# A change to a kernel

A Trainium2 kernel in raw Bass. Each change is traced through the code before it is run; then its result is given, and at the end why.

## The inputs

From the reference program:

~~~python
kernel_name = 'mk_gps_d2_gnn_r16_f355c3'
~~~

The reference program's inputs, by name, type and shape:

~~~text
x: float32 [625, 768]
src: int32 [10000]
dst: int32 [10000]
edge_type_3: int32 [10000]
node_type_3: int32 [625]
L0_gnn_node_emb: float32 [3, 128]
L0_gnn_w_rel1: float32 [3, 896, 896]
L0_gnn_w_root1: float32 [896, 896]
L0_gnn_b1: float32 [896]
L0_gnn_w_rel2: float32 [3, 896, 768]
L0_gnn_w_root2: float32 [896, 768]
L0_gnn_b2: float32 [768]
L0_gnn_w_rel3: float32 [3, 768, 768]
L0_gnn_w_root3: float32 [768, 768]
L0_gnn_b3: float32 [768]
L0_mix_W_qkv: float32 [768, 2304]
L0_mix_b_qkv: float32 [2304]
L0_mix_W_proj: float32 [768, 768]
L0_mix_b_proj: float32 [768]
L0_mix_random_features: float32 [256, 64]
L0_ffn_w_fc: float32 [192, 768]
L0_ffn_b_fc: float32 [192]
L0_ffn_w_proj: float32 [768, 192]
L0_ffn_b_proj: float32 [768]
L0_ffn_alpha_e: float32 [3]
L0_ffn_alpha_r: float32 [3]
L1_gnn_W: float32 [768, 768]
L1_gnn_b: float32 [768]
L1_mix_W_qkv: float32 [768, 2304]
L1_mix_W_proj: float32 [768, 768]
L1_mix_b_proj: float32 [768]
L1_mix_gamma: float32 [768]
L1_mix_beta: float32 [768]
L1_mix_random_features: float32 [256, 64]
L1_ffn_Wg_s: float32 [1, 768, 1536]
L1_ffn_Wu_s: float32 [1, 768, 1536]
L1_ffn_Wd_s: float32 [1, 1536, 768]
L1_ffn_Wg_r: float32 [8, 768, 1536]
L1_ffn_Wu_r: float32 [8, 768, 1536]
L1_ffn_Wd_r: float32 [8, 1536, 768]
L1_ffn_W_router: float32 [768, 8]
L1_ffn_expert_bias: float32 [8]
~~~

## The kernel

This version passes the check below. Parts that the changes do not touch are left out, as marked.

~~~python
from contextlib import ExitStack
import numpy as np
import concourse.bass as bass
from concourse import mybir
F32 = mybir.dt.float32
F32R = mybir.dt.float32r
BF16 = mybir.dt.bfloat16
F16 = mybir.dt.float16
I32 = mybir.dt.int32
U32 = mybir.dt.uint32
ALU = mybir.AluOpType
ACT = mybir.ActivationFunctionType
AX = mybir.AxisListType
P = 128
NODES = 625
TT = (NODES + P - 1) // P
TS = [min(P, NODES - P * t) for t in range(TT)]
HN = 314
NT = 2 * HN
# ... lines 20 to 24 left out
EDGES = 10000
EP = 125
ET = EDGES // EP
RELS = 3
# ... lines 29 to 35 left out
EXPERTS = 8
# ... lines 37 to 64 left out
def stream_splits(pool, st):
    for n, (kt, cols, _) in enumerate(st.chunks):
# ... lines 67 to 72 left out
        pool.tensor_tensor(hi, raw, st.one.broadcast_to([P, size]), ALU.mult).then_inc(st.hi_done, 1)
# ... lines 74 to 82 left out
def split_product_wide(pe, bank_pair, lhs, rhs, first, last):
    for i, (a, b) in enumerate(((0, 0), (0, 1), (1, 0))):
        for h in range(2):
            mm = pe.matmul(bank_pair[:, h, 0:HN], lhs[a], rhs(b, h),
# ... lines 87 to 102 left out
        bank = k.banks[2 * (t % 2) + j // 4]
        mm = pe.transpose(bank[:, (j % 4) * P:(j % 4) * P + ts], src[0:ts, j * P:(j + 1) * P], k.ident[0:ts, 0:ts])
    return mm
def to_feature_major_act(act, k, dst, t, turned, hi_done):
    act.wait_ge(turned, t + 1)
    for b, (j0, j1) in enumerate(((0, 4), (4, KD))):
        src = k.banks[2 * (t % 2) + b][:, 0:(j1 - j0) * P].rearrange("p (j n) -> p j n", n=P)[:, :, 0:TS[t]]
        act.activation(dst[:, j0:j1, 0, t * P:t * P + TS[t]], src, ACT.Copy).then_inc(hi_done, 1)
# ... lines 111 to 114 left out
        ins = dve.tensor_tensor(dst[:, j0:j1, 1, t * P:t * P + TS[t]], src,
                                dst[:, j0:j1, 0, t * P:t * P + TS[t]].bitcast(F32), ALU.subtract)
# ... lines 117 to 124 left out
def phase_norm(k, name, load_x=False, keep=False):
    with ExitStack() as ctx:
# ... lines 127 to 138 left out
        def _(pool):
            k.clear_last(pool)
            if load_x:
# ... lines 142 to 144 left out
                pool.affine_select(out=k.ident[:], in_=k.ident[:], compare_op=ALU.not_equal, fill=1.0, base=0,
                                   pattern=[[-1, P]], channel_multiplier=1).then_inc(s["consts"], 1)
        @block.vector
        def _(dve):
# ... lines 149 to 157 left out
            for t in range(TT):
# ... lines 159 to 161 left out
                dve.tensor_scalar(xn[0:ts, t % slots, :], k.x[0:ts, t, :], k.mv[0:ts, t, 0:1], k.rstd[0:ts, t:t + 1],
                                  ALU.subtract, ALU.mult).then_inc(s["xn_ready"], 1)
# ... lines 164 to 185 left out
def rsqrt_of_ve(dve, link, k, s):
# ... lines 187 to 189 left out
    link(dve.tensor_tensor(k.tmp5[:], k.rstd[:], k.rstd[:], ALU.mult))
    link(dve.tensor_tensor(k.tmp5[:], k.tmp5[:], k.ve[:], ALU.mult))
    link(dve.tensor_scalar(k.tmp5[:], k.tmp5[:], -0.5, 1.5, ALU.mult, ALU.add))
    link(dve.tensor_tensor(k.rstd[:], k.rstd[:], k.tmp5[:], ALU.mult))
def phase_attend(k, name, second, w_qkv, b_qkv, rf):
# ... lines 195 to 199 left out
    KV_SCALE = 1.0 / MF if second else 1.0 / (DH * MF)
    with ExitStack() as ctx:
# ... lines 202 to 248 left out
        def _(pe):
# ... lines 250 to 265 left out
            def project_qk(p):
# ... lines 267 to 269 left out
                for a in range(2):
# ... lines 271 to 275 left out
                    for j in range(KD):
                        mm = split_product_wide(pe, k.pair[2 - a], [w[:, j, a * P:(a + 1) * P] for w in wh],
                                                lambda b, h: k.xt[:, j, b, h * HN:(h + 1) * HN], j == 0, j == KD - 1)
# ... lines 279 to 294 left out
            def features_q(p):
                for m in range(4):
# ... lines 297 to 303 left out
                    pair = k.pair[0] if m % 2 == 0 else k.pair[3]
                    mm = split_product_wide(pe, pair, [rfbd[:, a, m * P:(m + 1) * P] for a in range(2)],
                                            lambda b, h: qk[:, 0, b, h * HN:(h + 1) * HN], True, not second)
                    if second:
                        for a in range(2):
                            for h in range(2):
                                mm = pe.matmul(pair[:, h, 0:HN], nh[:, m * P:(m + 1) * P],
                                               sq[:, 0, a, h * HN:(h + 1) * HN], start=False, stop=(a == 1))
# ... lines 312 to 345 left out
        def _(act):
            def high(dst, src, after, at_least, done):
                act.wait_ge(after, at_least)
                act.activation(dst, src, ACT.Copy).then_inc(done, 1)
# ... lines 350 to 364 left out
            for p in range(PAIRS):
# ... lines 366 to 377 left out
                for m in range(4):
# ... lines 379 to 386 left out
                    pair = k.pair[0] if m % 2 == 0 else k.pair[3]
                    f = pf[:, m % 2, :]
                    act.activation(halves(f), pair[:, :, 0:HN], FUNC).then_inc(s["pq_f"], 1)
# ... lines 390 to 395 left out
                act.activation(kvf[:], kvb[:, 0:4 * VW].rearrange("p (m v) -> p m v", v=VW), ACT.Copy,
                               scale=KV_SCALE).then_inc(s["kv_f"], 1)
# ... lines 398 to 400 left out
                if not second:
                    for t in range(TT):
                        act.wait_ge(s["at_mm"], p * TT + t + 1)
                        act.activation(a_sb[0:TS[t], t, p * P:(p + 1) * P].rearrange("p (h d) -> p h d", d=DH),
                                       k.banks[t % 2][0:TS[t], 0:2 * VW].rearrange("p (h d) -> p h d", d=VW)[:, :, 0:DH],
                                       ACT.Copy).then_inc(s["at_out"], 1)
        @block.vector
        def _(dve):
# ... lines 409 to 444 left out
            def qk_parts(p):
                for a in range(2):
# ... lines 447 to 450 left out
                    src = k.pair[2 - a][:, :, 0:HN]
                    if second:
# ... lines 453 to 456 left out
                        dve.tensor_tensor(sqf[:], qkf[:, a, :], qkf[:, a, :], ALU.mult).then_inc(s["sq_f"], 1)
# ... lines 458 to 466 left out
            for p in range(PAIRS):
# ... lines 468 to 479 left out
                if second:
                    for t in range(TT):
# ... lines 482 to 486 left out
                        for hd in range(2):
                            ins = dve.tensor_scalar(a_sb[0:ts, t, (2 * p + hd) * DH:(2 * p + hd + 1) * DH],
                                                    o[:, hd, 0:DH], den[0:ts, 1, hd:hd + 1], None, ALU.mult)
                        ins.then_inc(s["at_out"], 1)
                        dve.wait_ge(s["at_out"], p * TT + t + 1)
def phase_project(k, name, second, w_proj, b_proj, x_src, gamma=None, beta=None):
    chunks = [one_chunk(w_proj, 256, c * 256) for c in range(3)]
    with ExitStack() as ctx:
# ... lines 495 to 547 left out
        def _(dve):
# ... lines 549 to 554 left out
            if second:
                for t in range(TT):
                    ins = dve.tensor_scalar(y_sb[0:TS[t], t, :], k.x[0:TS[t], t, :], k.mv[0:TS[t], t, 0:1],
                                            k.rstd[0:TS[t], t:t + 1], ALU.subtract, ALU.mult)
                link(ins)
            for t in range(TT):
                ins = dve.tensor_tensor(y_all[0:TS[t], t, :], y_all[0:TS[t], t, :], bp[0:TS[t], :], ALU.add)
            link(ins)
            for i in range(3 * TT):
                c, t = i // TT, i % TT
                y = y_all[0:TS[t], t, c * 256:(c + 1) * 256]
                dve.wait_ge(s["proj_mm"], i + 1)
                dve.tensor_tensor(y, k.banks[4 + i % 2][0:TS[t], 0:256], y, ALU.add).then_inc(s["proj_out"], 1)
            if second:
                dve.wait_ge(s["proj_out"], 3 * TT)
                norm_stats(dve, link, k, y_sb, k.mv)
                rsqrt_of_var(dve, link, k, s)
                for op in range(4):
                    for t in range(TT):
                        ts = TS[t]
                        y = y_sb[0:ts, t, :]
                        if op == 0:
                            ins = dve.tensor_scalar(y, y, k.mv[0:ts, t, 0:1], k.rstd[0:ts, t:t + 1], ALU.subtract, ALU.mult)
                        elif op == 3:
                            ins = dve.tensor_tensor(k.x[0:ts, t, :], k.x[0:ts, t, :], y, ALU.add)
                        else:
                            ins = dve.tensor_tensor(y, y, gb[0:ts, op - 1, :], ALU.mult if op == 1 else ALU.add)
# ... lines 582 to 587 stand in the diff
        c0 = s * NT
        while c0 < (s + 1) * NT:
            c1 = min((s + 1) * NT, (c0 // 512 + 1) * 512)
            pieces.append((s, c0, c1, c0 // 512 not in seen))
            seen.add(c0 // 512)
            c0 = c1
    return pieces
def phase_counts(k, src, dst, edge_type, node_emb, node_type):
    flat = k.psum[:].rearrange("p b n -> p (b n)")
    with ExitStack() as ctx:
# ... lines 598 to 606 stand in the diff
        ones_f = k.sb("ones_f", [P, P], F32)
        ones = k.sb("ones_r", [P, P], F32R)
        pos = k.sb("count_pos", [P, NT], F32)
        cnt = k.sb("count_rel", [P, NT], F32)
        emb_sb = k.sb("node_emb", [RELS, EMB], F32)
        type_i = k.sb("type_i", [RELS, NODES], I32)
        type_f = k.sb("type_f", [RELS, NODES], F32)
        own = k.sb("own_type", [RELS, 1], F32)
# ... lines 615 to 621 stand in the diff
        def _(sp):
            for i, e in enumerate((src, dst, edge_type)):
                sp.dma_start(edges_i[:, i, :], e.rearrange("(p j) -> p j", p=EP)).then_inc(s["loaded"], 16)
            sp.dma_start(emb_sb[:], node_emb).then_inc(s["emb_loaded"], 16)
            for r in range(RELS):
                sp.dma_start(type_i[r:r + 1, :], node_type.rearrange("(a n) -> a n", a=1)).then_inc(s["emb_loaded"], 16)
            sp.wait_ge(s["total_made"], 2)
            sp.dma_start(k.total_dram, total[:].rearrange("p t n -> p (t n)")).then_inc(s["saved"], 16)
            sp.wait_ge(s["saved"], 16)
        @block.gpsimd
        def _(pool):
            k.clear_last(pool)
            pool.iota(iota_i[:], [[1, SW]], base=0, channel_multiplier=0).then_inc(s["iota_made"], 1)
            pool.iota(own[:], [[0, 1]], base=0, channel_multiplier=1,
                      allow_small_or_imprecise_dtypes=True).then_inc(s["own_made"], 1)
        @block.vector
        def _(dve):
            link = Link(dve, s["chain"])
            dve.memset(ones_f[:], 1.0).then_inc(s["ones_made"], 1)
            link(dve.memset(onehot[:], 0.0))
            dve.wait_ge(s["iota_made"], 1)
# ... lines 643 to 664 stand in the diff
                link(dve.tensor_scalar(halves(pos[:]), sums, 0.0, None, ALU.is_gt))
                link(dve.tensor_scalar(halves(cnt[:]), sums, 1.0, None, ALU.max))
                link(dve.reciprocal(cnt[:], cnt[:]))
                link(dve.tensor_tensor(k.inv[:, r, :], cnt[:], pos[:], ALU.mult))
            dve.tensor_tensor(total[:], k.C[:, 0, :, :].bitcast(F32), k.C[:, 1, :, :].bitcast(F32), ALU.add).then_inc(s["total_made"], 1)
            dve.wait_ge(s["total_made"], 1)
            dve.tensor_tensor(total[:], total[:], k.C[:, 2, :, :].bitcast(F32), ALU.add).then_inc(s["total_made"], 1)
            dve.wait_ge(s["emb_loaded"], 64)
            link(dve.tensor_copy(type_f[:], type_i[:]))
            dve.wait_ge(s["own_made"], 1)
            dve.tensor_scalar(onehot[:, 0:NODES], type_f[:], own[:, 0:1], None, ALU.is_equal).then_inc(s["emb_made"], 1)
            dve.wait_ge(s["emb_hi"], 1)
            dve.tensor_tensor(halves(k.et[:, 0, 1, :]), k.pair[3][:, :, 0:HN], halves(k.et[:, 0, 0, :].bitcast(F32)),
                              ALU.subtract)
        @block.scalar
# ... lines 680 to 689 stand in the diff
        def _(pe):
            def count(u, seq, first, last):
                pe.wait_ge(s["hot"], seq + 1)
                for t, c0, c1, opens in pieces:
                    mm = pe.matmul(flat[:, c0:c1], src_hot[:, u, t * P:(t + 1) * P],
# ... lines 695 to 703 stand in the diff
                    for u in range(UNROLL):
# ... lines 705 to 712 stand in the diff
                        mm = pe.matmul(k.pair[r][:, h, 0:HN], ones[:], k.C[:, r, t, h * HN:(h + 1) * HN],
                                       start=(t == 0), stop=(t == TT - 1))
                mm.then_inc(s["sum_mm"], 1)
            pe.wait_ge(s["emb_made"], 1)
            for h in range(2):
                mm = pe.matmul(k.pair[3][:, h, 0:HN], emb_sb[:], onehot[:, h * HN:(h + 1) * HN], start=True, stop=True)
            mm.then_inc(s["emb_ready"], 1)
def phase_rgcn(k, name, h_in, h_out, w_rel, w_root, bias):
    d_in, d_out = w_root.shape
    kt, mt = d_in // P, d_out // P
    cuts = [(c, min(256, d_out - c)) for c in range(0, d_out, 256)]
    chunks = [(kt, w, [(0, w, weight_view(m)[:, :, c:c + w])])
              for c, w in cuts for m in (w_rel[0], w_rel[1], w_rel[2], w_root)]
    with ExitStack() as ctx:
        k.begin(ctx)
        st = Stream(k, f"{name}_w", chunks, kt * 256, 2, 2)
        y = k.sb(f"{name}_y", [P, 2, TT, 2, 256], F32R)
        room = k.a[:].rearrange("p t d -> p (t d)")
        acc = room[:, RELS * NT:(RELS + 2) * NT].rearrange("p (m n) -> p m n", m=2)
        part = room[:, (RELS + 2) * NT:(RELS + 3) * NT]
        b = k.sb(f"{name}_b", [P, mt], F32)
        s = signals(k, name, (
# ... lines 735 to 737 left out
        y_at = {(c, r): RELS * c + r for c in range(len(cuts)) for r in range(RELS)}
# ... lines 739 to 743 left out
        for c in range(len(cuts)):
            for r in range(RELS):
# ... lines 746 to 749 left out
        def _(sp):
            sp.dma_start(b[:], bias.rearrange("(m p) -> p m", p=P), allow_slow_non_contiguous=True).then_inc(s["small"], 16)
# ... lines 752 to 757 left out
        def _(pe):
            for kind, c, r in jobs:
# ... lines 760 to 773 left out
                for m in range(w // P):
                    i = g_at[c, r] + m
                    pair = k.pair[2 + i % 2]
                    if i >= 2:
                        pe.wait_ge(s["g_read"], i - 1)
                    if kind == "G":
                        v = y_at[c, r]
                        pe.wait_ge(s["y_lo"], TT * (v + 1))
                        for t in range(TT):
                            for a in range(2):
                                for h in range(2):
                                    mm = pe.matmul(pair[:, h, 0:HN], y[0:TS[t], v % 2, t, a, m * P:(m + 1) * P],
                                                   k.C[0:TS[t], r, t, h * HN:(h + 1) * HN],
                                                   start=(t == 0 and a == 0), stop=(t == TT - 1 and a == 1))
                    else:
                        pe.wait_ge(st.lo_done, 4 * c + 4)
                        wh = st.views(4 * c + 3)
                        for j in range(kt):
                            mm = split_product_wide(pe, pair, [v[:, j, m * P:(m + 1) * P] for v in wh],
                                                    lambda b_, h: h_in(j)[:, b_, h * HN:(h + 1) * HN], j == 0, j == kt - 1)
                    mm.then_inc(s["g_mm"], 1)
        @block.scalar
        def _(act):
            for kind, c, r in jobs:
                w = cuts[c][1]
                if kind == "Y":
                    v = y_at[c, r]
                    if v >= 2:
                        pc, pr = divmod(v - 2, RELS)
                        act.wait_ge(s["g_mm"], g_at[pc, pr] + cuts[pc][1] // P)
                    for t in range(TT):
                        i = TT * v + t
                        act.wait_ge(s["y_mm"], i + 1)
                        act.activation(y[0:TS[t], v % 2, t, 0, 0:w], k.banks[i % 3][0:TS[t], 0:w], ACT.Copy).then_inc(s["y_hi"], 1)
                elif kind == "G" and r == 2:
                    for m in range(w // P):
                        i = 2 * c + m
                        act.wait_ge(s["h_f"], i + 1)
                        act.activation(h_out(i)[:, 0, :], acc[:, m, :], ACT.Copy).then_inc(s["h_hi"], 1)
        @block.vector
        def _(dve):
            link = Link(dve, s["chain"])
            dve.wait_ge(s["small"], 16)
            for kind, c, r in jobs:
# ... lines 818 to 826 left out
                for m in range(w // P):
                    i = g_at[c, r] + m
                    src = k.pair[2 + i % 2][:, :, 0:HN]
                    sum_ = acc[:, m, :]
                    dve.wait_ge(s["g_mm"], i + 1)
                    if kind == "G" and r == 0:
                        if c > 0:
                            dve.wait_ge(s["h_lo"], 2 * (c - 1) + m + 1)
                        dve.tensor_tensor(halves(sum_), src, halves(k.inv[:, r, :]), ALU.mult).then_inc(s["g_read"], 1)
                        dve.wait_ge(s["g_read"], i + 1)
                    elif kind == "G":
                        dve.tensor_tensor(halves(part), src, halves(k.inv[:, r, :]), ALU.mult).then_inc(s["g_read"], 1)
# ... lines 839 to 888 left out
def phase_save(k, name):
    with ExitStack() as ctx:
        k.begin(ctx)
        saved = k.sem(f"{name}_saved")
# ... lines 893 to 898 left out
        def _(sp):
            for t in range(TT):
                sp.dma_start(k.x_dram[t * P:t * P + TS[t], :], k.x[0:TS[t], t, :]).then_inc(saved, 16)
            sp.wait_ge(saved, 16 * TT)
def gnn_block(k, I):
    with ExitStack() as ctx:
        k.enter(ctx)
        k.et = k.sb("et_sb", [P, 1, 2, NT], F32R)
        k.C = k.sb("counts", [P, RELS, TT, NT], F32R)
        k.inv = k.a[:].rearrange("p t d -> p (t d)")[:, 0:RELS * NT].rearrange("p (r n) -> p r n", r=RELS)
        k.total_dram = k.nc.dram_tensor("count_total_dram", (P, TT * NT), F32).ap()
        phase_counts(k, I["src"], I["dst"], I["edge_type_3"], I["L0_gnn_node_emb"], I["node_type_3"])
# ... lines 911 to 914 left out
        phase_rgcn(k, "g1", first, second, I["L0_gnn_w_rel1"], I["L0_gnn_w_root1"], I["L0_gnn_b1"])
        phase_rgcn(k, "g2", second, first, I["L0_gnn_w_rel2"], I["L0_gnn_w_root2"], I["L0_gnn_b2"])
        phase_rgcn(k, "g3", first, second, I["L0_gnn_w_rel3"], I["L0_gnn_w_root3"], I["L0_gnn_b3"])
# ... lines 918 to 921 left out
GELU_C = float(np.sqrt(2.0 / np.pi))
def phase_ffn(k, name, w_fc, b_fc, w_proj, b_proj, alpha_e, alpha_r):
    with ExitStack() as ctx:
# ... lines 925 to 958 left out
        def _(dve):
# ... lines 960 to 962 left out
            link(dve.tensor_reduce(sum_r[:], al[:, 3:6], AX.X, ALU.add))
            link(dve.tensor_scalar(coef[:], al[:, 0:3], sum_r[:, 0:1], None, ALU.mult))
            link(dve.tensor_tensor(coef[:, 1:2], coef[:, 1:2], coef[:, 2:3], ALU.add))
            link(dve.tensor_tensor(coef[:, 0:1], coef[:, 0:1], coef[:, 1:2], ALU.add))
            for i, (c0, c1) in enumerate(spans):
                dve.tensor_scalar(bp[:, c0:c1], bp[:, c0:c1], coef[:, i:i + 1], None, ALU.mult)
                ins = dve.tensor_scalar(fc[:, :, c0:c1], fc[:, :, c0:c1], coef[0:HP, i:i + 1], None, ALU.mult)
            link(ins)
            link(dve.tensor_scalar(bf[:], bf[:], coef[0:HP, 0:1], None, ALU.mult))
# ... lines 972 to 979 left out
            for g in range(2):
                w = w1f[:, g, :]
                link(dve.tensor_copy(w.rearrange("p (b n) -> p b n", b=2), pr_t[g]))
                for i, (c0, c1) in enumerate(spans):
                    ins = dve.tensor_scalar(w[:, c0:c1], w[:, c0:c1], coef[0:HP, i:i + 1], None, ALU.mult)
# ... lines 985 to 988 left out
            for g in range(2):
                dve.wait_ge(s["h_mm"], g + 1)
                link(dve.tensor_scalar(halves(hf[:, g, :]), k.pair[g][0:HP, :, 0:HN], bf[:, g:g + 1], None, ALU.add))
                link(dve.tensor_tensor(g1[:, g, :], hf[:, g, :], hf[:, g, :], ALU.mult))
                link(dve.tensor_scalar(g1[:, g, :], g1[:, g, :], 0.044715, 1.0, ALU.mult, ALU.add))
                dve.tensor_tensor(g1[:, g, :], g1[:, g, :], hf[:, g, :], ALU.mult).then_inc(s["g_in"], 1)
            for g in range(2):
                dve.wait_ge(s["g_tanh"], g + 1)
                link(dve.tensor_scalar(g2[:, g, :], g2[:, g, :], 0.5, 0.5, ALU.mult, ALU.add))
                dve.tensor_tensor(hf[:, g, :], hf[:, g, :], g2[:, g, :], ALU.mult).then_inc(s["h_f"], 1)
# ... lines 999 to 1007 left out
        def _(act):
            act.wait_ge(s["w_f"], 1)
            act.activation(w0[:, 0, :, :], w0f[:], ACT.Copy).then_inc(s["w_hi"], 1)
            act.activation(w1[:, 0, :, :], w1f[:], ACT.Copy).then_inc(s["w_hi"], 1)
            for g in range(2):
                act.wait_ge(s["g_in"], g + 1)
                act.activation(g2[:, g, :], g1[:, g, :], ACT.Tanh, scale=GELU_C).then_inc(s["g_tanh"], 1)
            for g in range(2):
                act.wait_ge(s["h_f"], g + 1)
                act.activation(h[:, g, 0, :], hf[:, g, :], ACT.Copy).then_inc(s["h_hi"], 1)
        @block.tensor
        def _(pe):
# ... lines 1020 to 1030 left out
            for g in range(2):
                for j in range(KD):
                    mm = split_product_wide(pe, k.pair[g][0:HP], [w0[:, a, j, g * HP:(g + 1) * HP] for a in range(2)],
                                            lambda b, hh: k.xt[:, j, b, hh * HN:(hh + 1) * HN], j == 0, j == KD - 1)
# ... lines 1035 to 1045 left out
def phase_gcn(k, name, w, bias):
    chunks = [one_chunk(w, 256, c * 256) for c in range(3)]
    with ExitStack() as ctx:
        k.begin(ctx)
        st = Stream(k, f"{name}_w", chunks, WE_MIX, 2, 3)
        total = k.sb(f"{name}_total", [P, TT, NT], F32)
        adj = k.sb(f"{name}_adj", [P, TT, NT], F32R)
        ones = k.sb(f"{name}_ones", [P, 2], F32)
# ... lines 1054 to 1062 left out
        def _(sp):
            sp.dma_start(total[:].rearrange("p t n -> p (t n)"), k.total_dram).then_inc(s["loaded"], 16)
            sp.dma_start(bp[:], bias.partition_broadcast(P)).then_inc(s["loaded"], 16)
# ... lines 1066 to 1071 left out
        def _(dve):
            link = Link(dve, s["chain"])
            link(dve.memset(ones[:], 1.0))
            dve.wait_ge(s["loaded"], 32)
            for t in range(TT):
                ts = TS[t]
                ins = dve.tensor_tensor(total[0:ts, t, t * P:t * P + ts], total[0:ts, t, t * P:t * P + ts],
# ... lines 1079 to 1094 left out
            for i in range(3 * TT):
# ... lines 1096 to 1099 left out
                dve.tensor_scalar(yf[0:TS[t], i % 2, :], k.banks[i % 2][0:TS[t], 0:256], k.rstd[0:TS[t], t:t + 1], None,
                                  ALU.mult).then_inc(s["y_f"], 1)
# ... lines 1102 to 1104 left out
            for i in range(2 * TT):
# ... lines 1106 to 1108 left out
                dve.scalar_tensor_tensor(x, k.banks[2 + i % 2][0:TS[t], 0:384], k.rstd[0:TS[t], t:t + 1], x,
                                         ALU.mult, ALU.add).then_inc(s["o_read"], 1)
        @block.scalar
        def _(act):
            act.wait_ge(s["looped"], 1)
            act.activation(adj[:], total[:], ACT.Copy).then_inc(s["adj_made"], 1)
            act.wait_ge(s["var_ready"], 1)
            act.activation(k.root[:], k.ve[:], ACT.Sqrt).then_inc(s["root_ready"], 1)
            for i in range(3 * TT):
                c, t = divmod(i, TT)
                act.wait_ge(s["y_f"], i + 1)
                act.activation(y[0:TS[t], t, 0, c * 256:(c + 1) * 256], yf[0:TS[t], i % 2, :], ACT.Copy).then_inc(s["y_hi"], 1)
        @block.tensor
        def _(pe):
            pe.wait_ge(s["looped"], 1)
            for t in range(TT):
                for u in range(TT):
                    mm = pe.matmul(k.banks[7][0:TS[t], 2 * t:2 * t + 2], total[0:TS[u], u, t * P:t * P + TS[t]],
                                   ones[0:TS[u], :], start=(u == 0), stop=(u == TT - 1))
# ... lines 1128 to 1156 left out
JC = JOBS + 1
# ... lines 1158 to 1160 left out
def phase_router(k, name, w_router, bias):
    with ExitStack() as ctx:
# ... lines 1163 to 1170 left out
        iota_i = k.sb(f"{name}_iota_i", [P, CAP], I32)
        iota = k.sb(f"{name}_iota", [P, EXPERTS], F32)
        slot_i = k.sb(f"{name}_slot_i", [P, len(ST)], I32)
        hot = k.sb(f"{name}_hot", [P, TT, 4, EXPERTS], F32)
# ... lines 1175 to 1180 left out
        ones = k.sb(f"{name}_ones", [P, P], BF16)
        weight = k.sb(f"{name}_weight", [P, TT, JC], F32)
        over = k.sb(f"{name}_over", [P, EXPERTS], F32)
        before = k.sb(f"{name}_before", [P, EXPERTS + 1], F32)
# ... lines 1185 to 1194 left out
        def _(sp):
            sp.dma_start(wf[:], weight_view(w_router)).then_inc(s["loaded"], 16)
            sp.dma_start(b[:], bias.partition_broadcast(P)).then_inc(s["loaded"], 16)
        @block.gpsimd
        def _(pool):
# ... lines 1200 to 1204 left out
            pool.affine_select(out=k.later[:], in_=k.later[:], compare_op=ALU.is_gt, fill=0.0, base=0,
                               pattern=[[-P, TT], [1, NT]], channel_multiplier=-1).then_inc(s["later_made"], 1)
            pool.wait_ge(s["later_made"], 2)
            pool.affine_select(out=k.later[:], in_=k.later[:], compare_op=ALU.not_equal, fill=MARK, base=0,
                               pattern=[[-P, TT], [1, NT]], channel_multiplier=-1).then_inc(s["later_made"], 1)
        @block.scalar
        def _(act):
            act.wait_ge(s["loaded"], 32)
            act.activation(w[:, 0, :, :], wf[:], ACT.Copy).then_inc(s["w_hi"], 1)
# ... lines 1214 to 1216 left out
            act.activation(k.job_w[:, :, :, 0], weight[:], ACT.Copy).then_inc(s["weight_hi"], 1)
        @block.tensor
        def _(pe):
# ... lines 1220 to 1232 left out
            for u in range(TT):
                mm = pe.matmul(k.banks[2][:, 0:EXPERTS], ones[0:TS[u], :], selb[0:TS[u], u, :],
# ... lines 1235 to 1237 left out
        def _(dve):
            link = Link(dve, s["chain"])
            dve.memset(logits[:], 0.0)
            dve.memset(ones[:], 1.0)
            dve.memset(weight[:], 0.0)
# ... lines 1243 to 1267 left out
            for t in range(TT):
                for r in range(2):
                    ins = dve.tensor_scalar(hot[:, t, r, :], iota[:], at_f[:, t, r:r + 1], None, ALU.is_equal)
            link(ins)
            link(dve.tensor_tensor(sel[:], hot[:, :, 0, :], hot[:, :, 1, :], ALU.add))
# ... lines 1273 to 1277 left out
            link(dve.tensor_tensor(wt[:, 1, :], ex[:], wt[:, 0, :], ALU.mult))
            for t in range(TT):
                for r in range(2):
                    ins = dve.tensor_scalar(hot[:, t, 2 + r, :], hot[:, t, r, :], wt[:, r, t:t + 1], None, ALU.mult)
            link(ins)
            link(dve.tensor_tensor(weight[:, :, 0:EXPERTS], hot[:, :, 2, :], hot[:, :, 3, :], ALU.add))
# ... lines 1284 to 1287 left out
            link(dve.tensor_scalar(over[:], k.banks[2][:, 0:EXPERTS], float(CAP), None, ALU.is_gt))
            for e in range(EXPERTS):
                link(dve.tensor_tensor(before[:, e + 1:e + 2], before[:, e:e + 1], over[:, e:e + 1], ALU.add))
            for q in range(OVER):
                j = EXPERTS + q
                link(dve.tensor_scalar(which[:, q, :], before[:, 0:EXPERTS], float(q), None, ALU.is_equal))
                link(dve.tensor_tensor(which[:, q, :], which[:, q, :], over[:], ALU.mult))
                dve.tensor_tensor(prod[:, 0, 0, :], which[:, q, :], iota[:], ALU.mult)
                for i, src in enumerate((k.job_rank[:, :, 0:EXPERTS], weight[:, :, 0:EXPERTS], sel[:])):
                    ins = dve.tensor_tensor(prod[:, 1 + i, :, :], src,
                                            which[:, q:q + 1, :].broadcast_to([P, TT, EXPERTS]), ALU.mult)
                link(ins)
                dve.tensor_reduce(expert_f[:, j:j + 1], prod[:, 0, 0, :], AX.X, ALU.add)
                for i, dst in enumerate((k.job_rank[:, :, j], weight[:, :, j], seen[:])):
                    ins = dve.tensor_reduce(dst, prod[:, 1 + i, :, :], AX.X, ALU.add)
                link(ins)
                link(dve.tensor_copy(k.job_sel[:, :, j], seen[:]))
            dve.tensor_scalar(k.job_rank[:, :, EXPERTS:JOBS], k.job_rank[:, :, EXPERTS:JOBS], -float(CAP), None, ALU.add)
            dve.memset(k.job_off[:, EXPERTS:JOBS], -float(CAP))
            dve.tensor_copy(k.job_expert[:], expert_f[:])
            link(dve.tensor_scalar(count_f[:], before[:, EXPERTS:EXPERTS + 1], float(EXPERTS), None, ALU.add))
            dve.tensor_copy(k.job_count[:], count_f[:]).then_inc(s["weight_made"], 1)
            dve.wait_ge(s["weight_hi"], 1)
            dve.tensor_tensor(k.job_w[:, :, :, 1], weight[:], k.job_w[:, :, :, 0].bitcast(F32), ALU.subtract)
GC = 384
FT = D // P
def phase_shared_expert(k, name, wg, wu, wd):
    RAW, SPL = 3, 4
    CH = 6
    with ExitStack() as ctx:
# ... lines 1318 to 1348 left out
        def _(pool):
            k.clear_last(pool)
            def unit(half, n, first):
                for i in range(CH):
# ... lines 1353 to 1356 left out
                    pool.tensor_tensor(whi[:, spl, :], raw[:, slot, :], k.one[:].broadcast_to([P, WE_MOE]), ALU.mult)\
# ... lines 1358 to 1362 left out
        def banks_of(half, f):
            q = (f + half) % 2
            return k.pair[2 * q], k.pair[2 * q + 1]
# ... lines 1366 to 1368 left out
        def _(pe):
# ... lines 1370 to 1372 left out
            def unit(half, n, first):
                for c in range(2):
                    for f in range(3 * c, 3 * c + 3):
# ... lines 1376 to 1383 left out
                        for g, pair in ((0, pg), (1, pu)):
# ... lines 1385 to 1387 left out
                            for j in range(KD):
                                mm = split_product_wide(pe, pair, [w[:, j, m * P:(m + 1) * P] for w in wh],
                                                        lambda b, h: k.xt[:, j, b, h * HN:(h + 1) * HN],
# ... lines 1391 to 1434 left out
        def _(act):
            def unit(half, n, first):
                for f in range(FT):
# ... lines 1438 to 1440 left out
                    act.activation(halves(act_g[:, f % 2, :]), banks_of(half, f)[0][:, :, 0:HN], ACT.Silu).then_inc(s["silu"], 1)
# ... lines 1442 to 1444 left out
                    act.activation(ht[:, f, 0, :], hf[:, f % 2, :], ACT.Copy).then_inc(s["h_hi"], 1)
            run(act, unit)
        @block.vector
        def _(dve):
            def unit(half, n, first):
                def low(f):
# ... lines 1451 to 1453 left out
                for f in range(FT):
# ... lines 1455 to 1458 left out
                    dve.tensor_tensor(halves(hf[:, f % 2, :]), banks_of(half, f)[1][:, :, 0:HN],
                                      halves(act_g[:, f % 2, :]), ALU.mult).then_inc(s["hf"], 1)
                    low(f)
# ... lines 1462 to 1479 left out
def phase_routed_experts(k, name, wg, wu, wd):
    with ExitStack() as ctx:
# ... lines 1482 to 1492 left out
        flat = k.xt[:].rearrange("p j a n -> p (j a n)")
        at = [0, KD * 2 * CAP, KD * 2 * CAP + len(ST) * NT, KD * 2 * CAP + len(ST) * NT + TT * CAP]
        xg = flat[:, at[0]:at[1]].rearrange("p (j a n) -> p j a n", j=KD, a=2)
        to_node = flat[:, at[1]:at[2]].rearrange("p (i n) -> p i n", n=NT)
        to_slot = flat[:, at[2]:at[3]].rearrange("p (t n) -> p t n", n=CAP)
# ... lines 1498 to 1509 left out
        def run(eng, body):
            count = eng.value_load(k.job_count[0:1, 0:1], min_val=EXPERTS, max_val=JOBS)
            body(0, True)
            with eng.Fori(1, count) as j:
# ... lines 1514 to 1523 left out
        def _(sp):
            def body(j, first):
                e = sp.value_load(k.job_expert[0:1, bass.ds(j, 1)], min_val=0, max_val=EXPERTS - 1)
                g, u, d = [v[bass.ds(e, 1)].rearrange("a (q p) f -> p (a q) f", p=P) for v in (wg, wu, wd)]
# ... lines 1528 to 1555 left out
        def _(act):
            def weights_high(j, i, first):
# ... lines 1558 to 1561 left out
                act.activation(whi[:, slot, :], raw[:, slot, :], ACT.Copy).then_inc(s["hi_done"], 1)
            def gather_high(n):
                for q in range(KD):
                    act.wait_ge(s["aux_mm"], n + (q + 1))
                    act.activation(xg[:, q, 0, :], aux_bank(AUX_AT["gather"] + q)[:, 0:CAP], ACT.Copy)\
                        .then_inc(s["aux_hi"], 1)
            def body(j, first):
                for i in range(NC):
# ... lines 1570 to 1572 left out
                    if is_hidden(i):
# ... lines 1574 to 1582 left out
                        act.activation(ht[:, r, 0, :], hf[:, f % 2, :], ACT.Copy).then_inc(s["h_hi"], 1)
                    elif half == 1:
# ... lines 1585 to 1588 left out
                        act.activation(y_hl[:, c, 0, :, :], yf[:], ACT.Copy).then_inc(s["y_hi"], 1)
                gather_high(j * AUX + (KD + AUX_AT["gather"]))
            for t in range(TT):
                act.activation(xn[0:TS[t], t, 0, :], k.a[0:TS[t], t, :], ACT.Copy).then_inc(s["split_hi"], 1)
            count = act.value_load(k.job_count[0:1, 0:1], min_val=EXPERTS, max_val=JOBS)
# ... lines 1594 to 1597 left out
            with act.Fori(1, count) as j:
# ... lines 1599 to 1602 left out
        def _(dve):
            link = Link(dve, s["chain"])
            def make_slots(j):
                for t in range(TT):
                    ins = dve.tensor_scalar(to_slot[0:TS[t], t, :], k.iota_slot[0:TS[t], :],
                                            k.job_rank[0:TS[t], t, bass.ds(j, 1)], None, ALU.is_equal)
                ins.then_inc(s["slot_made"], 1)
            def make_sel(j):
                dve.tensor_copy(sel_b[:], k.job_sel[:, :, bass.ds(j, 1)].broadcast_to([P, TT, P])).then_inc(s["sel_made"], 1)
# ... lines 1612 to 1622 left out
            def body(j, first):
                for i in range(NC):
                    half, r = divmod(i, HC)
                    if is_hidden(i):
# ... lines 1627 to 1631 left out
                        dve.tensor_tensor(hf[:, f % 2, :], k.banks[2 * (f % 2) + 1][:, 0:CAP], act_g[:, f % 2, :],
                                          ALU.mult).then_inc(s["hf"], 1)
# ... lines 1634 to 1636 left out
                        if f == 4:
                            dve.wait_ge(s["aux_mm"], j * AUX + (KD + 1))
                            for m in range(len(ST)):
                                dve.tensor_scalar(halves(to_node[0:ST[m], m, :]), k.pair[3][0:ST[m], :, 0:HN],
                                                  k.job_off[0:ST[m], bass.ds(j, 1)], k.slot_id[0:ST[m], m:m + 1],
                                                  ALU.add, ALU.is_equal).then_inc(s["mapped"], 1)
# ... lines 1643 to 1658 left out
                    for m in range(len(ST)):
# ... lines 1660 to 1662 left out
                        if half == 0:
                            if m == 0 and c == 0:
                                dve.wait_ge(s["aux_read"], j * AUX + (KD + 1))
                            dve.tensor_scalar(y0[0:ST[m], c, m, :], o, w_slot[0:ST[m], m:m + 1], None,
                                              ALU.mult).then_inc(s["y_read"], 1)
                        else:
# ... lines 1669 to 1672 left out
                            dve.scalar_tensor_tensor(yf[0:ST[m], m, :], o, w_slot[0:ST[m], m:m + 1],
                                                     y0[0:ST[m], c, m, :], ALU.mult, ALU.add).then_inc(s["y_read"], 1)
# ... lines 1675 to 1694 left out
        def _(pe):
# ... lines 1696 to 1705 left out
            def map_nodes(j):
                pe.wait_ge(s["aux_read"], j * AUX + KD)
                pe.wait_ge(s["sel_made"], j + 1)
                for t in range(TT):
                    for h in range(2):
                        pe.matmul(k.pair[3][:, h, 0:HN], sel_b[0:TS[t], t, :], k.later[0:TS[t], t, h * HN:(h + 1) * HN],
                                  start=(t == 0), stop=(t == TT - 1))
                for m in range(len(ST)):
                    for t in range(TT):
                        mm = pe.matmul(k.banks[6][0:ST[m], 400 + 2 * m:402 + 2 * m],
                                       to_slot[0:TS[t], t, m * P:m * P + ST[m]],
                                       k.job_w[0:TS[t], t, bass.ds(j, 1), :].rearrange("p a w -> p (a w)"),
# ... lines 1718 to 1770 left out
def experts_block(k, I):
    with ExitStack() as ctx:
# ... lines 1773 to 1779 left out
        k.job_expert = k.sb("job_expert", [P, JC], I32)
        k.job_count = k.sb("job_count", [P, 1], I32)
        k.slot_id = k.sb("slot_id", [P, len(ST)], F32)
        k.iota_slot = k.sb("iota_slot", [P, CAP], F32)
        k.later = k.sb("later", [P, TT, NT], BF16)
        phase_router(k, "ro", I["L1_ffn_W_router"], I["L1_ffn_expert_bias"])
        phase_shared_expert(k, "se", I["L1_ffn_Wg_s"], I["L1_ffn_Wu_s"], I["L1_ffn_Wd_s"])
        phase_routed_experts(k, "re", I["L1_ffn_Wg_r"], I["L1_ffn_Wu_r"], I["L1_ffn_Wd_r"])
SEM_SETS = (range(100, 160), range(160, 220))
class Kit:
    def __init__(self, nc, ctx):
        self.nc, self.outer, self.inner = nc, ctx, ctx
        self.phase, self.taken = 0, 0
    def enter(self, ctx):
        self.inner = ctx
    def begin(self, ctx):
        self.inner = ctx
        self.phase += 1
        self.taken = 0
    def sb(self, name, shape, dt):
        return self.inner.enter_context(self.nc.sbuf_tensor(name, shape, dt))
    def sem(self, name):
        num = SEM_SETS[self.phase % 2][self.taken]
        self.taken += 1
        return self.inner.enter_context(self.nc.semaphore(name, num=num))
# ... lines 1805 to 1811 stand in the diff
        psum = ctx.enter_context(nc.psum_tensor("psum", [P, 8, 512], F32))
        k.psum = psum
        k.banks = [psum[:, b, :] for b in range(8)]
        k.pair = [psum[:, 2 * b:2 * b + 2, :] for b in range(4)]
        k.x = k.sb("x_sb", [P, TT, D], F32)
        k.a = k.sb("a_sb", [P, TT, D], F32)
        k.xt = k.sb("xt_sb", [P, KD, 2, NT], F32R)
        k.ident = k.sb("ident", [P, P], F32)
        k.one = k.sb("one", [P, 1], F32)
        k.bn = k.sb("bn", [P, TT, 2, 6], F32)
        k.mv = k.sb("mv", [P, TT, 2], F32)
        k.ve = k.sb("ve", [P, TT], F32)
        k.root = k.sb("root", [P, TT], F32)
        k.rstd = k.sb("rstd", [P, TT], F32)
        k.tmp5 = k.sb("tmp5", [P, TT], F32)
        def first_norm():
            phase_norm(k, "n0", load_x=True)
        steps = [first_norm,
                 lambda: (phase_attend(k, "m0", False, I["L0_mix_W_qkv"], I["L0_mix_b_qkv"], I["L0_mix_random_features"]),
                          phase_project(k, "p0", False, I["L0_mix_W_proj"], I["L0_mix_b_proj"], I["x"])),
                 lambda: gnn_block(k, I),
                 lambda: (phase_norm(k, "n1"),
                          phase_ffn(k, "f0", I["L0_ffn_w_fc"], I["L0_ffn_b_fc"], I["L0_ffn_w_proj"], I["L0_ffn_b_proj"],
                                    I["L0_ffn_alpha_e"], I["L0_ffn_alpha_r"])),
                 lambda: (phase_norm(k, "n2"),
                          phase_save(k, "save"),
                          phase_attend(k, "m1", True, I["L1_mix_W_qkv"], None, I["L1_mix_random_features"]),
                          phase_project(k, "p1", True, I["L1_mix_W_proj"], I["L1_mix_b_proj"], k.x_dram,
                                        I["L1_mix_gamma"], I["L1_mix_beta"])),
                 lambda: phase_gcn(k, "gc", I["L1_gnn_W"], I["L1_gnn_b"]),
                 lambda: experts_block(k, I),
                 ]
        for step in steps[:stop]:
            step()
        k.begin(ctx)
        stored = k.sem("stored")
        block = ctx.enter_context(nc.Block())
        @block.sync
        def _(sp):
            for t in range(TT):
                sp.dma_start(out[t * P:t * P + TS[t], :], k.x[0:TS[t], t, :]).then_inc(stored, 16)
            sp.wait_ge(stored, 16 * TT)
def kernel(**inputs):
# ... lines 1855 to 1865 left out
    build(nc, args, out)
    r = _run(nc, [arrays], core_ids=[0])
    return r.results[0]["out_0"]
~~~

## The check

Each version is built for the chip and then run in the instruction-level simulator with its race detector on. The run must end, and the outputs must be finite and agree with the reference within bounds. A version can fail by a data race, a semaphore race, a deadlock, NaN or inf, wrong values, a read of memory that it has not written, or a refusal by the build. The simulator fills memory that was never written with NaN and refuses most reads of bytes that still belong to an earlier tile.

## Change 1, to the kernel above

~~~diff
--- before.py
+++ after.py
@@ -582,6 +582,8 @@
                     link(ins)
 UNROLL = 4
 SW = TT * P
+BASE = 256
+TO_INT = 1.5 * 2 ** 23
 def count_pieces():
     pieces, seen = [], set()
     for s in range(TT):
@@ -598,9 +600,16 @@
         k.begin(ctx)
         edges_i = k.sb("edges_i", [EP, 3, ET], I32)
         edges_f = k.sb("edges_f", [EP, 3, ET], F32)
-        of_rel = k.sb("of_rel", [EP, RELS, ET], F32)
+        over = k.sb("count_over", [P, 2], F32R)
         iota_i = k.sb("iota_i", [P, SW], I32)
         iota = k.sb("iota", [P, SW], F16)
+        weight = k.sb("edge_weight", [EP, 1 + RELS, ET], F32)
+        rounds = k.sb("count_rounds", [P, 1], I32)
+        checks = k.sb("count_checks", [P, 4], F32)
+        shift = k.sb("digit_shift", [P, 1], F32)
+        quot = k.sb("digit_quot", [P, 2, NT], F32)
+        upper = k.sb("digit_upper", [P, 2, NT], F32)
+        quot2 = k.sb("digit_quot2", [P, 2, NT], F32)
         src_hot = k.sb("src_hot", [EP, UNROLL, SW], BF16)
         dst_hot = k.sb("dst_hot", [EP, UNROLL, NT], BF16)
         total = k.sb("count_total", [P, TT, NT], F32)
@@ -615,7 +624,8 @@
         onehot = k.sb("type_onehot", [RELS, NT], F32)
         s = signals(k, "c", (
             "loaded", "iota_made", "chain", "hot", "tile_mm", "copied", "ones_made", "sum_mm", "sum_read",
-            "total_made", "saved", "emb_loaded", "own_made", "emb_made", "emb_ready", "emb_hi"))
+            "total_made", "saved", "quot", "upper", "low", "quot2",
+            "over_made", "shift_made", "top_digit", "all_copied", "check_mm", "rounds_made", "emb_loaded", "own_made", "emb_made", "emb_ready", "emb_hi"))
         block = ctx.enter_context(k.nc.Block())
         pieces = count_pieces()
         @block.sync
@@ -643,22 +653,59 @@
             dve.tensor_copy(iota[:], iota_i[:])
             dve.wait_ge(s["loaded"], 48)
             link(dve.tensor_copy(edges_f[:], edges_i[:]))
+            dve.memset(shift[:], -(BASE / 2 - 1) / BASE).then_inc(s["shift_made"], 1)
             for r in range(RELS):
-                link(dve.tensor_scalar(of_rel[:, r, :], edges_f[:, 2, :], float(r), None, ALU.is_equal))
+                ins = dve.tensor_scalar(weight[:, 1 + r, :], edges_f[:, 2, :], float(r), None, ALU.is_equal)
+                link(ins)
+            link(dve.scalar_tensor_tensor(weight[:, 0, :], weight[:, 2, :], float(BASE), weight[:, 1, :], ALU.mult, ALU.add))
+            link(dve.scalar_tensor_tensor(weight[:, 0, :], weight[:, 3, :], float(BASE ** 2), weight[:, 0, :],
+                                          ALU.mult, ALU.add))
             by_slot = edges_f[:].rearrange("e f (g u) -> e f u g", u=UNROLL)
-            rel_by_slot = of_rel[:].rearrange("e r (g u) -> e r u g", u=UNROLL)
+            weight_by_slot = weight[:].rearrange("e r (g u) -> e u (r g)", u=UNROLL)
             def one_hots(r, g, u, seq, wait):
                 if wait:
                     dve.wait_ge(s["tile_mm"], seq - UNROLL + 1)
                 dve.tensor_scalar(src_hot[:, u, :], iota[0:EP, :], by_slot[:, 0, u, bass.ds(g, 1)], None, ALU.is_equal)
                 dve.tensor_scalar(dst_hot[:, u, :], iota[0:EP, 0:NT], by_slot[:, 1, u, bass.ds(g, 1)],
-                                  rel_by_slot[:, r, u, bass.ds(g, 1)], ALU.is_equal, ALU.mult).then_inc(s["hot"], 1)
-            for r in range(RELS):
+                                  weight_by_slot[:, u, bass.ds(r * (ET // UNROLL) + g, 1)], ALU.is_equal, ALU.mult).then_inc(s["hot"], 1)
+            def all_one_hots(r, wait):
                 for u in range(UNROLL):
-                    one_hots(r, 0, u, r * ET + u, r > 0)
+                    one_hots(r, 0, u, r * ET + u, wait)
                 with dve.Fori(1, ET // UNROLL) as g:
                     for u in range(UNROLL):
                         one_hots(r, g, u, g * UNROLL + (r * ET + u), True)
+            all_one_hots(0, False)
+            for t in range(TT):
+                up = upper[:, t % 2, :]
+                dve.wait_ge(s["quot"], t + 1)
+                if t >= 2:
+                    dve.wait_ge(s["quot2"], t - 1)
+                dve.tensor_scalar(up, quot[:, t % 2, :], TO_INT, -TO_INT, ALU.add, ALU.add).then_inc(s["upper"], 1)
+                dve.wait_ge(s["upper"], t + 1)
+                dve.scalar_tensor_tensor(k.C[:, 0, t, :], up, -float(BASE), total[:, t, :],
+                                         ALU.mult, ALU.add).then_inc(s["low"], 1)
+                dve.wait_ge(s["quot2"], t + 1)
+                dve.tensor_scalar(k.C[:, 2, t, :], quot2[:, t % 2, :], TO_INT, -TO_INT, ALU.add, ALU.add)\
+                    .then_inc(s["top_digit"], 1)
+                dve.wait_ge(s["top_digit"], t + 1)
+                dve.scalar_tensor_tensor(k.C[:, 1, t, :], k.C[:, 2, t, :].bitcast(F32), -float(BASE), up,
+                                         ALU.mult, ALU.add).then_inc(s["copied"], 1)
+            dve.wait_ge(s["copied"], TT)
+            link(dve.tensor_reduce(checks[:, 0:1], k.C[:, 2, :, :].bitcast(F32).rearrange("p t n -> p (t n)"),
+                                   AX.X, ALU.max))
+            dve.tensor_scalar(over[:], checks[:, 0:1].broadcast_to([P, 2]), float(BASE), None, ALU.is_ge)\
+                .then_inc(s["over_made"], 1)
+            dve.wait_ge(s["check_mm"], 1)
+            dve.tensor_copy(checks[:, 1:2], k.banks[7][:, 0:1])
+            link(dve.tensor_reduce(checks[:, 2:3], k.pair[0][:, :, 0:HN], AX.XY, ALU.add))
+            link(dve.tensor_scalar(checks[:, 2:3], checks[:, 2:3], float(EDGES), None, ALU.not_equal))
+            link(dve.tensor_tensor(checks[:, 2:3], checks[:, 1:2], checks[:, 2:3], ALU.add))
+            link(dve.tensor_scalar(checks[:, 3:4], checks[:, 2:3], 0.5, float(RELS), ALU.is_gt, ALU.mult))
+            dve.tensor_copy(rounds[:], checks[:, 3:4]).then_inc(s["rounds_made"], 1)
+            dve.wait_ge(s["rounds_made"], 1)
+            again = dve.value_load(rounds[0:1, 0:1], min_val=0, max_val=RELS)
+            with dve.Fori(0, again) as r:
+                all_one_hots(r + 1, True)
             for r in range(RELS):
                 dve.wait_ge(s["sum_mm"], r + 1)
                 sums = k.pair[r][:, :, 0:HN]
@@ -680,10 +727,32 @@
         def _(act):
             act.wait_ge(s["ones_made"], 1)
             act.activation(ones[:], ones_f[:], ACT.Copy).then_inc(s["ones_made"], 1)
-            for r in range(RELS):
-                act.wait_ge(s["tile_mm"], ET * (r + 1))
+            act.wait_ge(s["shift_made"], 1)
+            act.wait_ge(s["tile_mm"], ET)
+            def second_quotient(t):
+                act.wait_ge(s["upper"], t + 1)
+                if t >= 2:
+                    act.wait_ge(s["top_digit"], t - 1)
+                act.activation(quot2[:, t % 2, :], upper[:, t % 2, :], ACT.Identity, bias=shift[:, 0:1],
+                               scale=1.0 / BASE).then_inc(s["quot2"], 1)
+            for t in range(TT):
+                if t >= 2:
+                    act.wait_ge(s["upper"], t - 1)
+                act.activation(total[:, t, :], flat[:, t * NT:(t + 1) * NT], ACT.Copy).then_inc(s["sum_read"], 1)
+                act.wait_ge(s["sum_read"], t + 1)
+                act.activation(quot[:, t % 2, :], total[:, t, :], ACT.Identity, bias=shift[:, 0:1],
+                               scale=1.0 / BASE).then_inc(s["quot"], 1)
+                if t >= 1:
+                    second_quotient(t - 1)
+            second_quotient(TT - 1)
+            act.wait_ge(s["rounds_made"], 1)
+            again = act.value_load(rounds[0:1, 0:1], min_val=0, max_val=RELS)
+            with act.Fori(0, again) as r:
+                act.wait_ge(s["tile_mm"], ET * r + 2 * ET)
                 for t in range(TT):
-                    act.activation(k.C[:, r, t, :], flat[:, t * NT:(t + 1) * NT], ACT.Copy).then_inc(s["copied"], 1)
+                    act.activation(k.C[:, bass.ds(r, 1), t, :].rearrange("p a n -> p (a n)"),
+                                   flat[:, t * NT:(t + 1) * NT], ACT.Copy).then_inc(s["copied"], 1)
+            act.activation(ones_f[:, 0:1], ones_f[:, 1:2], ACT.Copy).then_inc(s["all_copied"], 1)
             act.wait_ge(s["emb_ready"], 1)
             act.activation(halves(k.et[:, 0, 0, :]), k.pair[3][:, :, 0:HN], ACT.Copy).then_inc(s["emb_hi"], 1)
         @block.tensor
@@ -695,9 +764,7 @@
                                    dst_hot[:, u, c0 - t * NT:c1 - t * NT], start=(first and opens), stop=last,
                                    skip_group_check=True)
                 return mm
-            for r in range(RELS):
-                if r > 0:
-                    pe.wait_ge(s["copied"], TT * r)
+            def count_all(r):
                 for u in range(UNROLL):
                     count(u, r * ET + u, u == 0, False).then_inc(s["tile_mm"], 1)
                 with pe.Fori(1, ET // UNROLL - 1) as g:
@@ -705,8 +772,22 @@
                         count(u, g * UNROLL + (r * ET + u), False, False).then_inc(s["tile_mm"], 1)
                 for u in range(UNROLL):
                     count(u, r * ET + ET - UNROLL + u, False, u == UNROLL - 1).then_inc(s["tile_mm"], 1)
-            pe.wait_ge(s["copied"], TT * RELS)
+            count_all(0)
             pe.wait_ge(s["ones_made"], 2)
+            pe.wait_ge(s["copied"], TT)
+            for r in range(RELS):
+                for t in range(TT):
+                    for h in range(2):
+                        pe.matmul(k.pair[0][:, h, 0:HN], ones[:], k.C[:, r, t, h * HN:(h + 1) * HN],
+                                  start=(r == 0 and t == 0), stop=(r == RELS - 1 and t == TT - 1))
+            pe.wait_ge(s["over_made"], 1)
+            pe.matmul(k.banks[7][:, 0:2], ones[:], over[:], start=True, stop=True).then_inc(s["check_mm"], 1)
+            pe.wait_ge(s["rounds_made"], 1)
+            again = pe.value_load(rounds[0:1, 0:1], min_val=0, max_val=RELS)
+            with pe.Fori(0, again) as r:
+                pe.wait_ge(s["copied"], r * TT + TT)
+                count_all(r + 1)
+            pe.wait_ge(s["all_copied"], 1)
             for r in range(RELS):
                 for t in range(TT):
                     for h in range(2):
@@ -1805,7 +1886,7 @@
     def clear_last(self, pool):
         if self.phase > 1:
             pool.sem_clear(SEM_SETS[(self.phase + 1) % 2])
-def build(nc, I, out, stop=99):
+def build(nc, I, out, stop=7):
     with ExitStack() as ctx:
         k = Kit(nc, ctx)
         k.x_in = I["x"]
~~~

### Trace

1. Hunks, in order.
 - Constants `BASE = 256` and `TO_INT`.
 - `of_rel` gives way to `weight` (4 planes). New tiles: `over`, `rounds`, `checks`, `shift`, `quot`, `upper`, `quot2`.
 - Ten new semaphores.
 - Vector: packed weights, one counting pass, digit extraction into `k.C`, checks, a `Fori(0, again)` fallback.
 - Scalar: PSUM to `total`, two quotients, fallback copies, `all_copied`.
 - Tensor: one `count_all(0)`, a check sum in `k.pair[0]`, a check in `k.banks[7]`, fallback counts.
 - `stop=99` becomes `stop=7`.

2. Packing. `weight[:, 1 + r]` is the 0/1 mask of relation r. Plane 0 becomes mask0 + 256·mask1 + 65536·mask2, each step under `link`. Is that exact in BF16 `dst_hot`? Each edge has one type, so values are 0, 1, 256 or 65536, all powers of two. PSUM adds in fp32, exact below 2^24, which holds for digits under 256. With 10000 edges over 625 nodes, digits are expected to be small.

3. View `"e r (g u) -> e u (r g)"`: g stride 4 with count 20, r stride 80 = 20·4, so the merge is one step-4 run of 80. Pass 0 uses index g, 0..19. The fallback with r+1 = 3 reaches 3·20 + 19 = 79, the last. Both pointer scalars are F32, so the two share one dtype, which the Trainium skill asks for in its page on DVE scalar operands.

4. One-hot handshake. Pass 0: u = 0..3 write without a wait. At g = 1, u = 0, seq is 4 and the wait is `tile_mm` >= 1, the first use of slot 0. At g = 19, u = 3, seq is 79 and the wait is 76. The tensor queue counts 4 + 18·4 + 4 = 80 increments. Scalar waits for `ET` = 80, so the counts are complete.

5. Space. Persistent bytes with D = 768: 15360·2 + 30144 + 37680 + 5024 + 512, about 104 KB. The phase adds about 59 KB, 15072 of it the three digit tiles. That is far under the 208 KiB usable.

6. Digit arithmetic. For total = 256q + r, `quot` is q + (r − 127)/256, between q − 0.496 and q + 0.5. Adding and removing 1.5·2^23 in fp32 rounds to q for r up to 254. At r = 255 there is a tie; an odd q would round up and give a low digit of −1, changing the digit sum by −255, which the comparison with `EDGES` would see. Small counts never reach it. `C0 = total − 256·up`, `C2 = round(quot2)` and `C1 = up − 256·C2` give relations 0, 2 and 1 in the right planes. Small integers survive F32R.

7. Does the extraction loop deadlock?
 - Scalar t=0: `total`, `quot`=1. Vector t=0: `upper`=1, `low`, waits `quot2`>=1.
 - Scalar t=1: `quot`=2, then `second_quotient(0)` with `upper`>=1, so `quot2`=1. Vector finishes t=0 (`top_digit`=1, `copied`=1), then `upper`=2, and waits `quot2`>=2.
 - Scalar t=2: waits `upper`>=1, `quot`=3, then `second_quotient(1)`, `quot2`=2. Vector goes on to `upper`=3.
 - Scalar t=4: waits `upper`>=3, `quot`=5. `second_quotient(3)` needs `upper`>=4 and `top_digit`>=2, and gives 4. The final call needs 5 and 3. Vector t=4 needs `quot2`>=3 and then 5. All are met.

8. Slot reuse.
 - `quot[t%2]` is rewritten after `upper` >= t−1, so tile t−2 has been read.
 - `upper[t%2]` is rewritten after `quot2` >= t−1, the Scalar reader of t−2. Its Vector readers (the `low` and `C1` instructions) are covered by Vector's own wait for `upper` >= t in pass t−1, since that increment is on a later Vector instruction.
 - `quot2[t%2]` is rewritten after `top_digit` >= t−1.
 - Same-engine read after write: `total` is read behind `sum_read`, `up` behind `upper`, `C2` behind `top_digit`. Each has a semaphore, as the Trainium skill requires in its VectorE DRAIN warning.

9. `low` is incremented but never waited on. Can the tensor engine read `C0` early? The `low` instruction precedes the `copied` one on the strict-FIFO Vector queue, and waits on `quot2` and `top_digit` stand between them. `pe.wait_ge(s["copied"], TT)` covers it.

10. PSUM in the check. Counts fill 5·628 = 3140 columns, banks 0 to 6. The check sum restarts banks 0 and 1. Scalar's reads of `flat` come before `sum_read`, then `quot`, then `copied` = 5, so they are finished. Each half is in its own bank and starts only at r=0, t=0. Bank 7 is free, and `over` has two columns. The tensor engine waits `ones_made`>=2 and `over_made`>=1. Vector reads banks 7, 0 and 1 after `check_mm`; matmuls complete in order, so one increment covers all 31.

11. Check values. Column sums over all partitions and relations add to 10000, so `not_equal` gives 0. The `over` sum is 0 because `checks[:, 0:1]` is far below 256. Then `checks[:, 3:4]` = 0 and `rounds` = 0. The unlinked `tensor_copy` into `checks[:, 1:2]` precedes four linked instructions, so its reader two links later is covered. The output is F32, so no low-precision accumulation arises.

12. Runtime loops. All three engines wait `rounds_made`>=1 before `value_load`. With `again` = 0 a top-tested loop would skip the bodies. How the builder bounds r, and whether it takes a range that may be empty, is not printed; the existing `Fori(1, count)` has `min_val=EXPERTS`. If the fallback did run: Scalar waits 80r + 160, the tensor engine waits `copied` >= 5r + 5, and Vector's first wait is 80 + 0 − 3 = 77. Those counts agree, and each round replaces `C[r]` with the true single-relation counts. Even a bottom-tested loop would rewrite `C[0]` with equal values. The dynamic slice `k.C[:, bass.ds(r, 1), t, :]` merges a size-1 dim, like the existing `job_w` read.

13. Shared `copied`: Vector adds five, Scalar would add only after `rounds_made`, which follows Vector's own wait for five. No wait can be met by the wrong increments.

14. Final sums. The tensor engine waits `all_copied`, which follows `rounds_made`, which follows Vector's reads of banks 0, 1 and 7. Rewriting `pair[0]`, and `pair[3]` later, is therefore ordered. The `all_copied` activation overwrites `ones_f[:, 0:1]`; the only other reader made `ones`, already complete through `ones_made`, `check_mm` and `rounds_made`. Vector overwrites `total` after Scalar's last read (`quot` = 5) and its own `low` reads.

15. `stop=7`: `steps` has seven entries, so the slice keeps them all. Signals number about 30, against 60 per set. `Identity` is legal with a pointer bias, and `shift` is waited for through `shift_made`.

16. Weighing. No fault was found. The riskiest new access is the check sum's overwrite of banks 0 and 1, closed by `pe.wait_ge(s["copied"], TT)`. What remains is builder acceptance of the possibly empty nested dynamic loops. The forecast is a pass.

Verdict before the run: it passes the check (chance of passing: 80 in 100).

### Result

The version passed the check.

## Why change 1 passed

A near version failed with a data race:

~~~text
PsumBankConflict: PSUM bank conflict (core 0): DVE READ(psum) and the earlier Activation READ(psum) both use PSUM bank 1, partitions 0-31, and nothing orders them: the earlier instruction is Activation instruction #208 and engine DVE is only synchronized with Activation instructions through #207.
Prior Instruction I-3670 : ACT Activation out=[dt.float32@digit_quot_set+628:[[1256, 128], [1, 628]]] in=[dt.float32@psum_set+628:[[4096, 128], [1, 628]], dt.float32@digit_shift_set:[[1, 128], [1, 1]], 0.00390625, 0] func=ActivationFunctionType.Identity  update:S[c_quot]++1
[cut]
~~~

From that version to this one:

~~~diff
--- before.py
+++ after.py
@@ -683,5 +683,5 @@
                 dve.tensor_scalar(up, quot[:, t % 2, :], TO_INT, -TO_INT, ALU.add, ALU.add).then_inc(s["upper"], 1)
                 dve.wait_ge(s["upper"], t + 1)
-                dve.scalar_tensor_tensor(k.C[:, 0, t, :], up, -float(BASE), flat[:, t * NT:(t + 1) * NT],
+                dve.scalar_tensor_tensor(k.C[:, 0, t, :], up, -float(BASE), total[:, t, :],
                                          ALU.mult, ALU.add).then_inc(s["low"], 1)
                 dve.wait_ge(s["quot2"], t + 1)
@@ -739,5 +739,7 @@
                 if t >= 2:
                     act.wait_ge(s["upper"], t - 1)
-                act.activation(quot[:, t % 2, :], flat[:, t * NT:(t + 1) * NT], ACT.Identity, bias=shift[:, 0:1],
+                act.activation(total[:, t, :], flat[:, t * NT:(t + 1) * NT], ACT.Copy).then_inc(s["sum_read"], 1)
+                act.wait_ge(s["sum_read"], t + 1)
+                act.activation(quot[:, t % 2, :], total[:, t, :], ACT.Identity, bias=shift[:, 0:1],
                                scale=1.0 / BASE).then_inc(s["quot"], 1)
                 if t >= 1:
@@ -1885,5 +1887,5 @@
         if self.phase > 1:
             pool.sem_clear(SEM_SETS[(self.phase + 1) % 2])
-def build(nc, I, out, stop=3):
+def build(nc, I, out, stop=7):
     with ExitStack() as ctx:
         k = Kit(nc, ctx)
~~~

The easiest place to break is the digit loop, where Scalar and Vector run side by side over counts still in PSUM. A tile is 628 columns and a bank 512, so tile 0 (0 to 627) and tile 1 (628 to 1255) both touch bank 1.

In the near version Scalar's `quot` activation and Vector's `k.C[:, 0, t, :]` instruction both read `flat`. The message names the Scalar read at `psum_set+628`, which is tile 1, with output `digit_quot_set+628`. Vector is ordered only through #207. The Vector instruction is not named; likely it is the `low` one at t = 0, which waits for `quot` >= 1 and `upper` >= 1 while Scalar may already read tile 1.

The passing version has `act.activation(total[:, t, :], flat[:, t * NT:(t + 1) * NT], ACT.Copy)`. Scalar is then the only reader of `flat` in the loop, and Vector takes `total[:, t, :]` from SBUF. Scalar's own read of `total` is held by `act.wait_ge(s["sum_read"], t + 1)`. Vector next reads PSUM after `check_mm`, which follows `copied` = 5 and so every Scalar copy.

The deciding rule is in the message and in the Trainium skill's PSUM page: two engines on one bank and quadrant collide, reads against reads included.

On a chip. No chip run of this version is shown, and a pass in the simulator leaves that open.

The trace in hindsight. Step 10 came nearest: it orders Scalar's `flat` reads before the check sum and Vector's reads of banks 0, 1 and 7. But no step asked whether Vector and Scalar read one bank inside the digit loop, where tiles of 628 columns share bank 1. Step 8 says "`total` is read behind `sum_read`" without noting that the copy keeps Vector off PSUM. Step 16 names the overwrite of banks 0 and 1 as riskiest, closed by `copied`; the near run points to the loop instead. Step 12 left the builder's view of `Fori(0, again)` open; the build accepted it. `rounds` is 0, as step 11 derives. Steps 11 and 12 lean on the unprinted `Link` and `Fori`.

To carry over. When a change makes Scalar and Vector both work through PSUM slices that do not end on 512-column fp32 bank edges, list the banks of neighbouring slices and check that reads by the two engines are ordered too.
